# A change to a kernel

A Trainium2 kernel in raw Bass. Each change is traced through the code before it is run; then its result is given, and at the end why.

## The inputs

From the reference program:

~~~python
kernel_name = 'mk_gnn_preln_d1_gnn_r32_8086b9'
_drawn_inputs = setup_inputs
def setup_inputs(seed: int=0):
    np.random.seed(seed)
    _w = jnp.asarray
    def _rec_inputs():
        import jax
        import jax.numpy as jnp
        _gk = jax.random.key(seed)
        x = -0.000202 + 1 * jax.random.normal(jax.random.fold_in(_gk, 1), (50000, 128), jnp.float32)
        src = jax.random.randint(jax.random.fold_in(_gk, 2), (50000,), 0, 50000, jnp.int32)
        dst = jax.random.randint(jax.random.fold_in(_gk, 3), (50000,), 0, 50000, jnp.int32)
        _o = jnp.argsort(dst, stable=True)
        src = src[_o]
        dst = dst[_o]
        edge_attr_64 = 0.000155561 + 1.00019 * jax.random.normal(jax.random.fold_in(_gk, 11), (50000, 64), jnp.float32)
        return (x, src, dst, edge_attr_64)
    x, src, dst, edge_attr_64 = _rec_inputs()
    def _L0_gnn_setup():
        import jax, jax.numpy as jnp
        import numpy as np
        N_NODES, N_EDGES = (50000, 18750)
        NODE_DIM, EDGE_DIM = (128, 64)
        H, HD = (4, 32)
        key = jax.random.key(seed)
        k = jax.random.split(key, 6)
        node_features = jax.random.normal(k[0], (N_NODES, NODE_DIM), jnp.float32)
        edge_indices = jax.random.randint(k[1], (2, N_EDGES), 0, N_NODES, jnp.int32)
        edge_features = jax.random.normal(k[2], (N_EDGES, EDGE_DIM), jnp.float32)
        W_node = jax.random.normal(k[3], (H * HD, NODE_DIM), jnp.float32) / np.sqrt(NODE_DIM).astype(np.float32)
        W_edge = jax.random.normal(k[4], (H * HD, EDGE_DIM), jnp.float32) / np.sqrt(EDGE_DIM).astype(np.float32)
        a = jax.random.normal(k[5], (H, 3 * HD), jnp.float32)
        return {'node_features': node_features, 'edge_indices': edge_indices, 'edge_features': edge_features, 'W_node': W_node, 'W_edge': W_edge, 'a': a}
    _L0_gnn_all = _L0_gnn_setup()
    _L0_gnn_in = {k: v for k, v in _L0_gnn_all.items() if k in ('W_node', 'W_edge', 'a')}
    del _L0_gnn_all
    return {'x': x, 'src': src, 'dst': dst, 'edge_attr_64': edge_attr_64, 'L0_gnn_W_node': _L0_gnn_in['W_node'], 'L0_gnn_W_edge': _L0_gnn_in['W_edge'], 'L0_gnn_a': _L0_gnn_in['a']}
def setup_inputs(seed=0):
    import zlib
    import numpy as np
    out = dict(_drawn_inputs(seed))
    spreads = {}
    factors = {}
    for name, (base, spread) in spreads.items():
        noise = np.random.default_rng([zlib.crc32(name.encode()), seed]).standard_normal(out[name].shape)
        drawn = base * np.exp(spread * noise) if base else spread * noise
        out[name] = jnp.asarray(drawn.astype(out[name].dtype))
    for name, factor in factors.items():
        out[name] = (out[name] * factor).astype(out[name].dtype)
    return out
~~~

## The kernel

This version passes the check below. Parts that the changes do not touch are left out, as marked.

~~~python
import itertools
import concourse.bass as bass
from concourse import mybir
from contextlib import ExitStack
LOOP = 15
class Step:
    def __init__(self, turn, at):
        self.turn, self.at = turn, at
    def __add__(self, n):
        return Step(self.turn, self.at + n)
    def value(self, scale=1, plus=0):
        const = scale * self.at + plus
        return const if self.turn is None else self.turn * (LOOP * scale) + const
    def turns(self, ring, scale=1, plus=0):
        const = scale * (self.at // ring) + plus
        return const if self.turn is None else self.turn * (LOOP // ring * scale) + const
def general_path(nc, x, src, dst, edge, out, flag, w_h, w_tgt, w_edge, ident, ones, ring, banks):
    f32, i32 = mybir.dt.float32, mybir.dt.int32
    ALU, ACT, AX = mybir.AluOpType, mybir.ActivationFunctionType, mybir.AxisListType
    N, D = x.shape
    E, K = edge.shape
    H = w_tgt.shape[1]
    HD = D // H
    HC = D + H
    EPS = 1e-5
    NEWTON = 3
    GT = 125
    TILES = E // GT
    assert TILES * GT == E and N == E
    node_table = nc.dram_tensor("node_table_scratch", (N, HC + H), f32, kind="Internal").ap()
    max_table = nc.dram_tensor("max_table_scratch", (N, H), f32, kind="Internal").ap()
    sum_table = nc.dram_tensor("sum_table_scratch", (N, H + 1), f32, kind="Internal").ap()
    edge_scratch = nc.dram_tensor("edge_scratch", (E, K), f32, kind="Internal").ap()
    ctx = ExitStack()
    with ctx:
        used = 0
        def tile(width):
            nonlocal used
            used += width
            return ring[0:GT, used - width:used]
        def sem(name):
            return ctx.enter_context(nc.semaphore(name))
        rows, centred, squares, relu, relu_T = tile(D), tile(D), tile(D), tile(D), ring[0:D, 4 * D:4 * D + GT]
        used += D
        total, mean, square_sum, variance, rstd, root = (tile(1) for _ in range(6))
# ... lines 46 to 51 left out
        z_a, z_b, att, positive, tile_max, old_max, new_max = (tile(H) for _ in range(7))
# ... lines 53 to 71 left out
        def applies(engine):
            return engine.If(engine.value_load(flag[0:1, 0:1], min_val=0, max_val=1) < 1)
# ... lines 74 to 88 left out
                def load_ids(t, loaded):
                    here = bass.ds(t * GT, GT)
                    sp.dma_start(src_id, src[here].unsqueeze(1)).then_inc(loaded, 16)
                    sp.dma_start(dst_id, dst[here].unsqueeze(1)).then_inc(loaded, 16)
                    sp.dma_start(dst_ids, dst[here].unsqueeze(0).broadcast_to([GT, GT])).then_inc(loaded, 16)
                    return here
# ... lines 95 to 117 left out
            def gather(tile, table, ids, gathered):
                gp.indirect_dma_start(out=tile, out_offset=None, in_=table,
                                      in_offset=bass.IndirectOffsetOnAxis(ap=ids, axis=0)).then_inc(gathered, 16)
            def scatter(table, tile, ids, written):
                gp.indirect_dma_start(out=table, out_offset=bass.IndirectOffsetOnAxis(ap=ids, axis=0), in_=tile,
                                      in_offset=None).then_inc(written, 16)
# ... lines 124 to 153 left out
            def same_destination(t, steps, k):
                nc.vector.tensor_copy(dst_f, dst_id).then_inc(steps, 1)
                nc.vector.tensor_copy(dst_fs, dst_ids).then_inc(steps, 1)
                dve.wait_ge(steps, k(2))
                nc.vector.tensor_scalar(equal, dst_fs, dst_f, None, ALU.is_equal).then_inc(steps, 1)
# ... lines 159 to 254 left out
        def _(act):
            with applies(act):
                with act.Fori(0, TILES) as t:
                    act.wait_ge(b_diff, t + 1)
                    nc.scalar.activation(ex[:, 0:H], diff, ACT.Exp).then_inc(b_exp, 1)
                with act.Fori(0, TILES) as t:
                    act.wait_ge(c_gathered, t * (4 * 16) + 4 * 16)
                    nc.scalar.activation(em, dst_max, ACT.Exp, scale=-1.0).then_inc(c_exp, 1)
# ... lines 263 to 284 left out
def gat_layer(nc, x, src, dst, edge, w_node, w_edge, att, out):
    f32, i32, bf16 = mybir.dt.float32, mybir.dt.int32, mybir.dt.bfloat16
    ALU, ACT, AX = mybir.AluOpType, mybir.ActivationFunctionType, mybir.AxisListType
    N, D = x.shape
    E, K = edge.shape
    H = att.shape[0]
    HD = D // H
    EPS = 1e-5
    NEWTON = 3
    P = 128
    NT = 100
    UNITS = N // NT
    GU = 4
    STEPS = UNITS // GU
    GB = 5
    BU = GU * GB
    BATCHES = STEPS // GB
    UH = BU * H
    LONG = 3 * GB
    BR = LONG // GB
    SHORT = 3
    TURNED, MULTIPLIED, WEIGHED, SUMMED = 1, 2, 2 * GB + 1, 2 * GB + 2
    HC = D + H
    UC, UP = 4, UNITS // 4
    BL = 125
    NB = E // BL
    BP, BC = 100, NB // 100
    assert UNITS * NT == N and STEPS * GU == UNITS and BATCHES * GB == STEPS and NB * BL == E
    assert UC * UP == UNITS and BP * BC == NB and 2 * K == P and D == P and N == E
    start_scratch = nc.dram_tensor("window_start_scratch", (UNITS,), i32, kind="Internal").ap()
    flag_scratch = nc.dram_tensor("same_as_before_scratch", (UNITS, H, P + 1), f32, kind="Internal").ap()
    rel_scratch = nc.dram_tensor("relative_node_scratch", (UNITS * P,), bf16, kind="Internal").ap()
    ctx = ExitStack()
    with ctx:
        def sb(name, shape, dt=f32):
            return ctx.enter_context(nc.sbuf_tensor(name, shape, dt))
        def pb(name, shape, dt=f32):
            return ctx.enter_context(nc.psum_tensor(name, shape, dt))
        def sem(name):
            return ctx.enter_context(nc.semaphore(name))
        ident = sb("ident", [P, P])
        node_iota = sb("node_iota", [P, NT])
# ... lines 327 to 334 left out
        w_h = sb("w_h", [D, HC])
        w_tgt = sb("w_tgt", [D, H])
        w_edge2 = sb("w_edge2", [P, 2, H])
        dst_a = sb("dst_a", [BP, BC * BL], i32)
        pivot = sb("pivot", [BP, BC])
        below = sb("below", [UP, NB])
        block = sb("block", [UP, UC])
        block_i = sb("block_i", [UP, UC], i32)
        block_row = sb("block_row", [UP, UC, BL], i32)
        inblock = sb("inblock", [UP, UC])
        first = sb("first", [UP, UC])
        first_i = sb("first_i", [UP, UC], i32)
        dst_win = sb("dst_win", [UP, UC, P], i32)
        src_win = sb("src_win", [UP, UC, P], i32)
        src_winf = sb("src_winf", [UP, UC, P])
        dst_rel = sb("dst_rel", [UP, UC, P])
        same = sb("same", [UP, UC, P + 1])
        rel_bf = sb("rel_bf", [UP, UC, P], bf16)
        rel_col = sb("rel_col", [P, UNITS])
        src_col = sb("src_col", [P, UNITS], i32)
        starts = sb("starts", [1, UNITS], i32)
        idx = sb("idx", [P, BR, BU], i32)
        xs = sb("xs", [P, GB, GU, D])
        xn = sb("xn", [NT, BR, BU, D])
        hs = sb("hs", [P, BR, BU, HC])
        o = sb("o", [NT, GB, GU, D])
        mask = sb("mask", [P, BR, BU, NT])
        rel_row = sb("rel_row", [NT, GB, GU, P], bf16)
        maskT = sb("maskT", [NT, BR, BU, P], bf16)
        moments = sb("moments", [P, BR, BU, 2, 2, 3])
        wcol = sb("wcol", [P, BR, BU, H])
        rstd = sb("rstd", [P, BR, BU, 2])
        flags = sb("flags", [UH, BR, P + 1])
        early = hs[:, :, :, :].rearrange("p b u c -> p (b u c)")
        order = early[0:UP, 0:UC * (P - 1)].rearrange("p (c e) -> p c e", c=UC)
        inside = early[0:UP, UC * P:2 * UC * P]
        inversions = sb("inversions", [UP, 1])
        from_first = sb("from_first", [UP, 1])
        past_last = sb("past_last", [UP, 1])
# ... lines 374 to 390 left out
        z_src = sb("z_src", [P, BU, H])
        z_tgt = sb("z_tgt", [P, BU, H])
        z_a = sb("z_a", [P, BU, H])
        z_b = sb("z_b", [P, BU, H])
        z_l = sb("z_l", [P, BU, H])
# ... lines 396 to 415 left out
        p_out = pb("p_out", [P, GU, D])
        p_att = pb("p_att", [P, 512])
# ... lines 418 to 420 left out
        p_edge = p_att[:, 0:BR * UH].rearrange("p (b u h) -> p b u h", b=BR, u=BU)
        p_tgt = p_att[0:NT, BR * UH:(BR + 1) * UH].rearrange("p (u h) -> p u h", u=BU)
        p_z3 = p_z[:, 0:3 * UH].rearrange("p (u k h) -> p u k h", u=BU, k=3)
        pz_T = p_z[0:UH, 3 * UH:3 * UH + P]
# ... lines 425 to 446 left out
        h_done, h_sb, tgt_done, edge_done = sem("h_done"), sem("h_sb"), sem("tgt_done"), sem("edge_done")
        v_ready, sums_done, out_ready = sem("v_ready"), sem("sums_done"), sem("out_ready")
        gathers_begun = sem("gathers_begun")
        idx_ready, var4_ready, guess_ready, rstd_steps = sem("idx_ready"), sem("var4_ready"), sem("guess_ready"), sem("rstd_steps")
        tgt_steps, tgt3_ready, z3_done = sem("tgt_steps"), sem("tgt3_ready"), sem("z3_done")
        z_steps, z_ready, z_T, flag_steps = sem("z_steps"), sem("z_ready"), sem("z_T"), sem("flag_steps")
        max_steps, mseg_ready, diff_ready = sem("max_steps"), sem("mseg_ready"), sem("diff_ready")
        em_ready, ex_ready = sem("em_ready"), sem("ex_ready")
        sum_steps, wrow_ready, w_T, w_col = sem("sum_steps"), sem("wrow_ready"), sem("w_T"), sem("w_col")
        held_steps, held_ready, held_summed, holds_ready = (sem("held_steps"), sem("held_ready"), sem("held_summed"),
                                                            sem("holds_ready"))
        windows = ExitStack()
        windows_path = windows.enter_context(nc.Block())
        def pipeline(engine, step):
            head, last = SUMMED + LONG - 1, STEPS + SUMMED + 1
            turns = (STEPS - 1 - head) // LOOP
            for t in range(head):
                step(Step(None, t), t)
            with engine.Fori(0, turns) as turn:
                for t in range(head, head + LOOP):
                    step(Step(turn, t), t)
            for t in range(head + turns * LOOP, last):
                step(Step(None, t), t)
        def within(s, at_least=0):
            return s.turn is not None or at_least <= s.at < STEPS
        def wait(engine, semaphore, value):
            if not isinstance(value, int) or value > 0:
                engine.wait_ge(semaphore, value)
        def place(s):
            return (s.at // GB) % BR, slice(s.at % GB * GU, s.at % GB * GU + GU)
        @windows_path.sync
        def _(sp):
# ... lines 479 to 498 left out
            def load_nodes(s):
                b, us = place(s)
                wait(sp, sums_done, s.value(1, 1 - LONG))
                sp.dma_start(xn[:, b, us, :],
                             x[bass.ds(s.value(GU * NT), GU * NT), :].rearrange("(u n) d -> n u d", u=GU)
                             ).then_inc(node_loaded[s.at % LONG], 16)
            def load_edges(s):
                wait(sp, edge_T, s.value(1, 1 - GB))
                for u in range(GU):
                    start = sp.value_load(starts[0:1, bass.ds(s.value(GU, u), 1)], min_val=0, max_val=E - P)
                    sp.dma_start(ef[:, s.at % GB, u, :], edge[bass.ds(start, P), :]).then_inc(edge_loaded[s.at % GB], 16)
            def load_rows(s):
                wait(sp, maskT_ready, s.value(1, 1 - GB))
                sp.dma_start(rel_row[:, s.at % GB, :, :].rearrange("n u e -> n (u e)"),
                             rel_scratch[bass.ds(s.value(GU * P), GU * P)].unsqueeze(0).broadcast_to([NT, GU * P])
                             ).then_inc(rel_loaded[s.at % GB], 16)
            def load_flags(s):
                wait(sp, wrow_ready, s.turns(GB, 1, 1 - BR))
                sp.dma_start(flags[:, (s.at // GB) % BR, :],
                             flag_scratch[bass.ds(s.turns(GB, BU), BU), :, :].rearrange("u h e -> (u h) e")
                             ).then_inc(flags_loaded[(s.at // GB) % BR], 16)
            def step(t, at):
                for s in ([t, t + 1] if t.turn is None and at == 0 else []) + [t + 2]:
                    if within(s):
                        load_rows(s)
                        load_nodes(s)
                        load_edges(s)
                        if s.at % GB == 0:
                            load_flags(s)
                s = t + -SUMMED
                if within(s):
                    sp.wait_ge(out_ready, s.value(1, 1))
                    sp.dma_start(out[bass.ds(s.value(GU * NT), GU * NT), :].rearrange("(u n) d -> n u d", u=GU),
                                 o[:, s.at % GB, :, :]).then_inc(out_stored[s.at % GB], 16)
            pipeline(sp, step)
            for i in range(GB):
                sp.wait_ge(out_stored[i], 16 * len(range(i, STEPS, GB)))
        @windows_path.gpsimd
        def _(gp):
            nc.gpsimd.memset(ones[:, :], 1.0).then_inc(pool_const, 1)
            nc.gpsimd.iota(node_iota[:, :], pattern=[[1, NT]], base=0, channel_multiplier=0,
                           allow_small_or_imprecise_dtypes=True).then_inc(pool_const, 1)
            nc.gpsimd.iota(node_number[:, :], pattern=[[0, 1]], base=0, channel_multiplier=1,
                           allow_small_or_imprecise_dtypes=True).then_inc(pool_const, 1)
# ... lines 543 to 558 left out
            def gather(s):
                b, us = place(s)
                wait(gp, idx_ready, s.turns(GB, 1, 1))
                wait(gp, src_relu, s.value(1, 1 - GB))
                gp.sem_inc(gathers_begun, 1)
                for i, u in enumerate(range(us.start, us.stop)):
                    gp.indirect_dma_start(out=xs[:, s.at % GB, i, :], out_offset=None, in_=x,
                                          in_offset=bass.IndirectOffsetOnAxis(ap=idx[:, b, u:u + 1], axis=0)
                                          ).then_inc(src_gathered[s.at % GB], 16)
            def step(t, at):
                if t.turn is None and at == 0:
                    for k in range(3):
                        gather(t + k)
                if within(t + 3):
                    gather(t + 3)
            pipeline(gp, step)
        @windows_path.vector
        def _(dve):
# ... lines 577 to 643 left out
            def statistics(s, chain):
                b, us = place(s)
                dve.wait_ge(src_gathered[s.at % GB], s.turns(GB, 16 * GU, 16 * GU))
                flat = moments[:, b, :, :, :, :].rearrange("p u a c m -> p u a (c m)")
                for i, u in enumerate(range(us.start, us.stop)):
                    nc.vector.bn_stats(flat[:, u, 0, :], xs[:, s.at % GB, i, :]).then_inc(stats_raw, 1)
                    next(chain, None)
                dve.wait_ge(node_loaded[s.at % LONG], s.turns(LONG, 16, 16))
                for u in range(us.start, us.stop):
                    nc.vector.bn_stats(flat[0:NT, u, 1, :], xn[:, b, u, :]).then_inc(stats_raw, 1)
                    next(chain, None)
            def means(s):
                b, us = place(s)
                half = moments[:, b, us, :, :, :]
                wait(dve, node_relu, s.value(1, 1 - SHORT))
                dve.wait_ge(stats_raw, s.value(2 * GU, 2 * GU))
                nc.vector.scalar_tensor_tensor(negmean2[:, s.at % SHORT, :, :], half[:, :, :, 0, 1], -1.0, half[:, :, :, 1, 1],
                                               ALU.mult, ALU.subtract).then_inc(means_ready, 1)
            def masks(s, chain):
                b, us = place(s)
                wait(dve, sums_done, s.value(1, 1 - LONG))
                nc.vector.tensor_tensor(mask[:, b, us, :], node_iota[:, :].unsqueeze(1).broadcast_to([P, GU, NT]),
                                        rel_col[:, bass.ds(s.value(GU), GU)].unsqueeze(2).broadcast_to([P, GU, NT]),
                                        ALU.is_equal).then_inc(mask_ready, 1)
                next(chain, None)
                dve.wait_ge(rel_loaded[s.at % GB], s.turns(GB, 16, 16))
                wait(dve, z3_done, s.turns(GB, 1, 1 - BR))
                nc.vector.tensor_scalar(maskT[:, b, us, :], rel_row[:, s.at % GB, :, :], node_number[:, 0:1], None,
                                        ALU.is_equal).then_inc(maskT_ready, 1)
            def weigh(s):
                b, us = place(s)
                dve.wait_ge(w_col, s.turns(GB, 1, 1))
                wait(dve, sums_done, s.value(1, 1 - SHORT))
                nc.vector.tensor_tensor(v[:, s.at % SHORT, :, :].rearrange("p u (h j) -> p u h j", h=H),
                                        hs[:, b, us, 0:D].rearrange("p u (h j) -> p u h j", h=H),
                                        wcol[:, b, us, :].unsqueeze(3).broadcast_to([P, GU, H, HD]),
                                        ALU.mult).then_inc(v_ready, 1)
            def batch_of(s):
                return (s.at // GB) % BR, s.turns(GB)
            def variances(s):
                b, _ = batch_of(s)
                half = moments[:, b, :, :, :, :]
                k = lambda n: s.turns(GB, 4 + 3 * NEWTON, n)
                dve.wait_ge(means_ready, s.turns(GB, GB, GB))
                nc.vector.tensor_tensor(r4[:, :, :], half[:, :, :, 0, 1], half[:, :, :, 1, 1], ALU.subtract).then_inc(rstd_steps, 1)
                nc.vector.tensor_tensor(var4[:, :, :], half[:, :, :, 0, 2], half[:, :, :, 1, 2], ALU.add).then_inc(rstd_steps, 1)
                yield
                dve.wait_ge(rstd_steps, k(2))
                nc.vector.tensor_tensor(r4[:, :, :], r4[:, :, :], r4[:, :, :], ALU.mult).then_inc(rstd_steps, 1)
                nc.vector.tensor_scalar(var4[:, :, :], var4[:, :, :], 4.0 / D, 4.0 * EPS, ALU.mult, ALU.add).then_inc(rstd_steps, 1)
                yield
                dve.wait_ge(rstd_steps, k(4))
                nc.vector.tensor_tensor(var4[:, :, :], var4[:, :, :], r4[:, :, :], ALU.add).then_inc(var4_ready, 1)
                yield
                dve.wait_ge(var4_ready, s.turns(GB, 1, 1))
                nc.vector.tensor_scalar(rstd[:, b, :, :].bitcast(i32), var4[:, :, :].bitcast(i32), -0.5, float(0x5F3759DF),
                                        ALU.mult, ALU.add).then_inc(guess_ready, 1)
            def inverse_deviations(s):
                b, _ = batch_of(s)
                r = rstd[:, b, :, :]
                k = lambda n: s.turns(GB, 4 + 3 * NEWTON, n)
                dve.wait_ge(guess_ready, s.turns(GB, 1, 1))
                for i in range(NEWTON):
                    nc.vector.tensor_tensor(r4[:, :, :], r, r, ALU.mult).then_inc(rstd_steps, 1)
                    yield
                    dve.wait_ge(rstd_steps, k(5 + 3 * i))
                    nc.vector.scalar_tensor_tensor(r4[:, :, :], r4[:, :, :], -0.5, var4[:, :, :], ALU.mult, ALU.mult).then_inc(rstd_steps, 1)
                    yield
                    dve.wait_ge(rstd_steps, k(6 + 3 * i))
                    nc.vector.scalar_tensor_tensor(r, r4[:, :, :], 1.5, r, ALU.add, ALU.mult).then_inc(rstd_steps, 1)
                    yield
                    dve.wait_ge(rstd_steps, k(7 + 3 * i))
            def targets(s):
                b, _ = batch_of(s)
                dve.wait_ge(tgt_done, s.turns(GB, GB, GB))
                wait(dve, z3_done, s.turns(GB))
                k = lambda n: s.turns(GB, 5, n)
                nc.vector.tensor_tensor(tgt[:, :, :], p_tgt, rstd[0:NT, b, :, 1].unsqueeze(2).broadcast_to([NT, BU, H]),
                                        ALU.mult).then_inc(tgt_steps, 1)
                yield
                dve.wait_ge(tgt_steps, k(1))
                nc.vector.tensor_copy(tgt3[:, :, 0, :], tgt[:, :, :]).then_inc(tgt_steps, 1)
                yield
                dve.wait_ge(tgt_steps, k(2))
                nc.vector.tensor_tensor(tgt_rest[:, :, :], tgt[:, :, :], tgt3[:, :, 0, :], ALU.subtract).then_inc(tgt_steps, 1)
                yield
                dve.wait_ge(tgt_steps, k(3))
                nc.vector.tensor_copy(tgt3[:, :, 1, :], tgt_rest[:, :, :]).then_inc(tgt_steps, 1)
                yield
                dve.wait_ge(tgt_steps, k(4))
                nc.vector.tensor_tensor(tgt_rest2[:, :, :], tgt_rest[:, :, :], tgt3[:, :, 1, :], ALU.subtract).then_inc(tgt_steps, 1)
                yield
                dve.wait_ge(tgt_steps, k(5))
                nc.vector.tensor_copy(tgt3[:, :, 2, :], tgt_rest2[:, :, :]).then_inc(tgt3_ready, 1)
            def attention(s):
                b, _ = batch_of(s)
                k = lambda n: s.turns(GB, 4, n)
                dve.wait_ge(h_sb, s.turns(GB, GB, GB))
                nc.vector.tensor_tensor(z_src[:, :, :], hs[:, b, :, D:HC], rstd[:, b, :, 0].unsqueeze(2).broadcast_to([P, BU, H]),
                                        ALU.mult).then_inc(z_steps, 1)
                dve.wait_ge(edge_done, s.turns(GB, GB, GB))
                dve.wait_ge(z3_done, s.turns(GB, 1, 1))
                yield
                dve.wait_ge(z_steps, k(1))
                nc.vector.tensor_tensor(z_a[:, :, :], z_src[:, :, :], p_edge[:, b, :, :], ALU.add).then_inc(z_steps, 1)
                nc.vector.tensor_reduce(z_tgt[:, :, :], p_z3.rearrange("p u k h -> p u h k"), axis=AX.X, op=ALU.add).then_inc(z_steps, 1)
                yield
                dve.wait_ge(z_steps, k(3))
                nc.vector.tensor_tensor(z_b[:, :, :], z_a[:, :, :], z_tgt[:, :, :], ALU.add).then_inc(z_steps, 1)
                yield
                dve.wait_ge(z_steps, k(4))
                wait(dve, z_T, s.turns(GB))
                nc.vector.scalar_tensor_tensor(z_l[:, :, :], z_b[:, :, :], 0.2, z_b[:, :, :], ALU.mult, ALU.max).then_inc(z_ready, 1)
            def segments(s):
                b, _ = batch_of(s)
                dve.wait_ge(flags_loaded[b], s.turns(LONG, 16, 16))
                nc.vector.tensor_scalar(isend[:, :], flags[:, b, 1:P + 1], -1.0, 1.0, ALU.mult, ALU.add).then_inc(flag_steps, 1)
                nc.vector.tensor_tensor_scan(cfwd[:, :], flags[:, b, 0:P], ones[0:UH, :], 0.0, ALU.mult, ALU.add).then_inc(flag_steps, 1)
            def maxima(s):
                b, _ = batch_of(s)
                k = lambda n: s.turns(GB, 2, n)
                dve.wait_ge(z_T, s.turns(GB, 1, 1))
                nc.vector.tensor_tensor_scan(mfwd[:, :], flags[:, b, 0:P], pz_T, 0.0, ALU.mult, ALU.max).then_inc(max_steps, 1)
                yield
                dve.wait_ge(max_steps, k(1))
                dve.wait_ge(flag_steps, k(1))
                nc.vector.tensor_tensor(mend[:, :], mfwd[:, :], isend[:, :], ALU.mult).then_inc(max_steps, 1)
                yield
                dve.wait_ge(max_steps, k(2))
                wait(dve, em_ready, s.turns(GB))
                nc.vector.tensor_tensor_scan(mseg[:, ::-1], flags[:, b, 1:P + 1][:, ::-1], mend[:, ::-1], 0.0,
                                             ALU.mult, ALU.max).then_inc(mseg_ready, 1)
                yield
                dve.wait_ge(mseg_ready, s.turns(GB, 1, 1))
                wait(dve, ex_ready, s.turns(GB))
                nc.vector.tensor_tensor(diff[:, :], pz_T, mseg[:, :], ALU.subtract).then_inc(diff_ready, 1)
            def normalise(s):
                b, _ = batch_of(s)
                k = lambda n: s.turns(GB, 6, n)
                dve.wait_ge(ex_ready, s.turns(GB, 1, 1))
                nc.vector.tensor_tensor_scan(sfwd[:, :], flags[:, b, 0:P], ex[:, :], 0.0, ALU.mult, ALU.add).then_inc(sum_steps, 1)
                dve.wait_ge(em_ready, s.turns(GB, 1, 1))
                dve.wait_ge(flag_steps, s.turns(GB, 2, 2))
                nc.vector.scalar_tensor_tensor(rest[:, :], cfwd[:, :], float(E), em[:, :], ALU.subtract, ALU.mult).then_inc(sum_steps, 1)
                yield
                dve.wait_ge(sum_steps, k(2))
                nc.vector.tensor_tensor(den[:, :], sfwd[:, :], rest[:, :], ALU.subtract).then_inc(sum_steps, 1)
                yield
                dve.wait_ge(sum_steps, k(3))
                nc.vector.tensor_tensor(dend[:, :], den[:, :], isend[:, :], ALU.mult).then_inc(sum_steps, 1)
                yield
                dve.wait_ge(sum_steps, k(4))
                nc.vector.tensor_tensor_scan(dseg[:, ::-1], flags[:, b, 1:P + 1][:, ::-1], dend[:, ::-1], 0.0,
                                             ALU.mult, ALU.add).then_inc(sum_steps, 1)
                yield
                dve.wait_ge(sum_steps, k(5))
                nc.vector.reciprocal(rden[:, :], dseg[:, :]).then_inc(sum_steps, 1)
                yield
                dve.wait_ge(sum_steps, k(6))
                wait(dve, w_T, s.turns(GB))
                nc.vector.tensor_tensor(wrow[:, :], ex[:, :], rden[:, :], ALU.mult).then_inc(wrow_ready, 1)
            def weight_columns(s):
                b, _ = batch_of(s)
                dve.wait_ge(w_T, s.turns(GB, 1, 1))
                nc.vector.tensor_tensor(wcol[:, b, :, :], pw_c, rstd[:, b, :, 0].unsqueeze(2).broadcast_to([P, BU, H]),
                                        ALU.mult).then_inc(w_col, 1)
            def step(t, at):
                g = at % GB
                last_batch = t + -GB
                closing = at >= GB and within(last_batch + -g)
                ended = at >= 2 * GB and within(last_batch + -GB + -g)
                chain = iter(())
                if ended and g == 0:
                    chain = normalise(last_batch + -GB)
                if ended and g == 1:
                    weight_columns(last_batch + -GB)
                if closing and g == 1:
                    chain = inverse_deviations(last_batch)
                if closing and g == 3:
                    chain = attention(last_batch)
                if closing and g == 4:
                    chain = maxima(last_batch)
                if within(t):
                    statistics(t, chain)
                    means(t)
                    if g == 0 and at > 0 and within(t + GB):
                        nc.vector.tensor_copy(idx[:, (at // GB + 1) % BR, :],
                                              src_col[:, bass.ds(t.turns(GB, BU, BU), BU)]).then_inc(idx_ready, 1)
                    if g == GB - 1:
                        chain = itertools.chain(chain, variances(t))
                    if g == 1 and closing:
                        chain = itertools.chain(chain, targets(last_batch))
                    next(chain, None)
                    masks(t, chain)
                    next(chain, None)
                elif closing and g == 1:
                    chain = itertools.chain(chain, targets(last_batch))
                if closing and g == 2:
                    segments(last_batch)
                for _ in chain:
                    pass
                if within(t + -WEIGHED):
                    weigh(t + -WEIGHED)
            pipeline(dve, step)
        @windows_path.scalar
        def _(act):
            def relu_rows(s):
                b, us = place(s)
                act.wait_ge(means_ready, s.value(1, 1))
                wait(act, src_T, s.value(1, 1 - SHORT))
                for i, u in enumerate(range(us.start, us.stop)):
                    last = nc.scalar.activation(rs[:, s.at % SHORT, i, :], xs[:, s.at % GB, i, :], ACT.Relu, scale=2.0, bias=negmean2[:, s.at % SHORT, i, 0:1])
                last.then_inc(src_relu, 1)
                wait(act, node_T, s.value(1, 1 - SHORT))
                for i, u in enumerate(range(us.start, us.stop)):
                    last = nc.scalar.activation(rn[:, s.at % SHORT, i, :], xn[:, b, u, :], ACT.Relu, scale=2.0, bias=negmean2[0:NT, s.at % SHORT, i, 1:2])
                last.then_inc(node_relu, 1)
            def step(t, at):
                g = at % GB
                if at >= GB and within(t + -GB + -g) and g == 4:
                    act.wait_ge(mseg_ready, t.turns(GB))
                    wait(act, wrow_ready, t.turns(GB, 1, -1))
                    nc.scalar.activation(em[:, :], mseg[:, :], ACT.Exp, scale=-1.0).then_inc(em_ready, 1)
                    act.wait_ge(diff_ready, t.turns(GB))
                    nc.scalar.activation(ex[:, :], diff[:, :], ACT.Exp).then_inc(ex_ready, 1)
                if within(t):
                    relu_rows(t)
                s = t + -SUMMED
                if within(s):
                    act.wait_ge(sums_done, s.value(1, 1))
                    wait(act, out_stored[s.at % GB], s.turns(GB, 16))
                    nc.scalar.copy(o[:, s.at % GB, :, :], p_out[0:NT, :, :]).then_inc(out_ready, 1)
                s = t + -MULTIPLIED
                if within(s):
                    b, us = place(s)
                    act.wait_ge(h_done, s.value(1, 1))
                    wait(act, v_ready, s.value(1, 1 - LONG))
                    nc.scalar.copy(hs[:, b, us, :].rearrange("p (q u) c -> p q u c", q=2), ph).then_inc(h_sb, 1)
                s = t + -TURNED
                if within(s):
                    act.wait_ge(edge_T, s.value(1, 1))
                    wait(act, edge_done, s.value(1, 1 - SHORT))
                    nc.scalar.copy(efT[:, s.at % SHORT, :, :], pe_T).then_inc(edge_T_sb, 1)
                    act.wait_ge(src_T, s.value(1, 1))
                    wait(act, h_done, s.value(1, 1 - SHORT))
                    nc.scalar.copy(rsT[:, s.at % SHORT, :, :], p_src[:, :, :]).then_inc(src_T_sb, 1)
                    act.wait_ge(node_T, s.value(1, 1))
                    wait(act, tgt_done, s.value(1, 1 - SHORT))
                    nc.scalar.copy(rnT[:, s.at % SHORT, :, :], pn).then_inc(node_T_sb, 1)
            pipeline(act, step)
        @windows_path.tensor
        def _(pe):
# ... lines 896 to 913 left out
            for c in range(UC):
                last = nc.tensor.transpose(p_src[:, :, :].rearrange("p u e -> p (u e)")[:, c * UP:(c + 1) * UP],
                                           dst_rel[:, c, :], ident[0:UP, 0:UP])
            last.then_inc(rel_turned, 1)
            pe.wait_ge(held_ready, 1)
            nc.tensor.matmul(p_node[0:1, 0:1], held[:, :], ones[0:UP, 0:1], start=True, stop=True).then_inc(held_summed, 1)
            pe.wait_ge(w_ready, 4)
            pe.wait_ge(cols_ready, 2)
            pe.wait_ge(holds_ready, 1)
            def sums(s):
                b, us = place(s)
                wait(pe, out_ready, s.value())
                pe.wait_ge(node_loaded[s.at % LONG], s.turns(LONG, 16, 16))
                pe.wait_ge(v_ready, s.value(1, 1))
                for i, u in enumerate(range(us.start, us.stop)):
                    nc.tensor.matmul(p_out[0:NT, i, :], ident[0:NT, 0:NT], xn[:, b, u, :], start=True, stop=False)
                    last = nc.tensor.matmul(p_out[0:NT, i, :], mask[:, b, u, :], v[:, s.at % SHORT, i, :], start=False, stop=True)
                last.then_inc(sums_done, 1)
            def products(s):
                b, us = place(s)
                pe.wait_ge(src_T_sb, s.value(1, 1))
                wait(pe, h_sb, s.value())
                for i in range(GU):
                    last = nc.tensor.matmul(ph[:, i // 2, i % 2, :], rsT[:, s.at % SHORT, i, :], w_h[:, :], start=True, stop=True)
                last.then_inc(h_done, 1)
                pe.wait_ge(edge_T_sb, s.value(1, 1))
                wait(pe, tgt_steps, s.turns(GB, 5, -4))
                for q in range(2):
                    u = us.start + 2 * q
                    last = nc.tensor.matmul(p_edge[:, b, u:u + 2, :], efT[:, s.at % SHORT, q, :], w_edge2[:, :, :],
                                            start=True, stop=True)
                last.then_inc(edge_done, 1)
                pe.wait_ge(node_T_sb, s.value(1, 1))
                for i, u in enumerate(range(us.start, us.stop)):
                    last = nc.tensor.matmul(p_tgt[:, u, :], rnT[:, s.at % SHORT, i, :], w_tgt[:, :], start=True, stop=True)
                last.then_inc(tgt_done, 1)
            def transposes(s):
                b, us = place(s)
                pe.wait_ge(edge_loaded[s.at % GB], s.turns(GB, 16 * GU, 16 * GU))
                wait(pe, edge_T_sb, s.value())
                for q in range(2):
                    last = nc.tensor.transpose(pe_T[:, q, :], ef[:, s.at % GB, 2 * q:2 * q + 2, :].rearrange("p u k -> p (u k)"),
                                               ident[:, :])
                last.then_inc(edge_T, 1)
                pe.wait_ge(src_relu, s.value(1, 1))
                wait(pe, src_T_sb, s.value())
                for i in range(GU):
                    last = nc.tensor.transpose(p_src[:, i, :], rs[:, s.at % SHORT, i, :], ident[:, :])
                last.then_inc(src_T, 1)
                pe.wait_ge(node_relu, s.value(1, 1))
                wait(pe, node_T_sb, s.value())
                for i in range(GU):
                    last = nc.tensor.transpose(pn[:, i, :], rn[:, s.at % SHORT, i, :], ident[0:NT, 0:NT])
                last.then_inc(node_T, 1)
            def step(t, at):
                g = at % GB
                if within(t + -SUMMED):
                    sums(t + -SUMMED)
                batch = at >= GB and within(t + -GB + -g)
                b = (at // GB - 1) % BR
                if batch and g == 3:
                    pe.wait_ge(z_ready, t.turns(GB))
                    nc.tensor.transpose(pz_T, z_l[:, :, :].rearrange("p u h -> p (u h)"), ident[:, :]).then_inc(z_T, 1)
                if within(t + -MULTIPLIED):
                    products(t + -MULTIPLIED)
                if batch and g == 2:
                    pe.wait_ge(tgt3_ready, t.turns(GB))
                    pe.wait_ge(maskT_ready, t.turns(GB, GB))
                    wait(pe, w_col, t.turns(GB, 1, -1))
                    for u in range(BU):
                        last = nc.tensor.matmul(p_z3[:, u, :, :], maskT[:, b, u, :], tgt3[:, u, :, :], start=True, stop=True)
                    last.then_inc(z3_done, 1)
                if within(t + -TURNED):
                    transposes(t + -TURNED)
                if g == 0 and at >= 2 * GB and within(t + -2 * GB):
                    pe.wait_ge(wrow_ready, t.turns(GB, 1, -1))
                    nc.tensor.transpose(pw_c.rearrange("p u h -> p (u h)"), wrow[:, :], ident[0:UH, 0:UH]).then_inc(w_T, 1)
            pipeline(pe, step)
        windows.close()
        general_path(nc, x, src, dst, edge, out, windows_hold, w_h[:, :], w_tgt[:, :], w_edge2[:, 0, :], ident, ones,
                     hs[:, :, :, :].rearrange("p b u c -> p (b u c)"), (p_node, p_misc))
_INS = ['x', 'src', 'dst', 'edge_attr_64', 'L0_gnn_W_node', 'L0_gnn_W_edge', 'L0_gnn_a']
def kernel(**inputs):
# ... lines 997 to 1002 left out
    for name in _INS:
        a = _np.ascontiguousarray(inputs[name])
        arrays[f"in_{name}_dram"] = a
        args.append(nc.dram_tensor(f"in_{name}_dram", a.shape, _mybir.dt.from_np(a.dtype), kind="ExternalInput").ap())
    out = nc.dram_tensor("out_0_dram", arrays["in_x_dram"].shape, _mybir.dt.float32, kind="ExternalOutput").ap()
# ... lines 1008 to 1011 left out
~~~

## The check

Each version is built for the chip and then run in the instruction-level simulator with its race detector on. The run must end, and the outputs must be finite and agree with the reference within bounds. A version can fail by a data race, a semaphore race, a deadlock, NaN or inf, wrong values, a read of memory that it has not written, or a refusal by the build. The simulator fills memory that was never written with NaN and refuses most reads of bytes that still belong to an earlier tile.

## Change 1, to the kernel above

~~~diff
--- before.py
+++ after.py
@@ -1,4 +1,5 @@
 import itertools
+import numpy as np
 import concourse.bass as bass
 from concourse import mybir
 from contextlib import ExitStack
@@ -302,8 +303,10 @@
     UH = BU * H
     LONG = 3 * GB
     BR = LONG // GB
-    SHORT = 3
-    TURNED, MULTIPLIED, WEIGHED, SUMMED = 1, 2, 2 * GB + 1, 2 * GB + 2
+    SHORT = 5
+    TURNED, MULTIPLIED, WEIGHED, SUMMED = 1, 2, 2 * GB, 2 * GB + 1
+    COPIED, STORED = SUMMED + 1, SUMMED + 2
+    AHEAD = 3
     HC = D + H
     UC, UP = 4, UNITS // 4
     BL = 125
@@ -335,21 +338,12 @@
         w_h = sb("w_h", [D, HC])
         w_tgt = sb("w_tgt", [D, H])
         w_edge2 = sb("w_edge2", [P, 2, H])
-        dst_a = sb("dst_a", [BP, BC * BL], i32)
         pivot = sb("pivot", [BP, BC])
-        below = sb("below", [UP, NB])
         block = sb("block", [UP, UC])
         block_i = sb("block_i", [UP, UC], i32)
-        block_row = sb("block_row", [UP, UC, BL], i32)
         inblock = sb("inblock", [UP, UC])
         first = sb("first", [UP, UC])
         first_i = sb("first_i", [UP, UC], i32)
-        dst_win = sb("dst_win", [UP, UC, P], i32)
-        src_win = sb("src_win", [UP, UC, P], i32)
-        src_winf = sb("src_winf", [UP, UC, P])
-        dst_rel = sb("dst_rel", [UP, UC, P])
-        same = sb("same", [UP, UC, P + 1])
-        rel_bf = sb("rel_bf", [UP, UC, P], bf16)
         rel_col = sb("rel_col", [P, UNITS])
         src_col = sb("src_col", [P, UNITS], i32)
         starts = sb("starts", [1, UNITS], i32)
@@ -358,7 +352,7 @@
         xn = sb("xn", [NT, BR, BU, D])
         hs = sb("hs", [P, BR, BU, HC])
         o = sb("o", [NT, GB, GU, D])
-        mask = sb("mask", [P, BR, BU, NT])
+        mask = sb("mask", [P, SHORT, GU, NT])
         rel_row = sb("rel_row", [NT, GB, GU, P], bf16)
         maskT = sb("maskT", [NT, BR, BU, P], bf16)
         moments = sb("moments", [P, BR, BU, 2, 2, 3])
@@ -366,8 +360,24 @@
         rstd = sb("rstd", [P, BR, BU, 2])
         flags = sb("flags", [UH, BR, P + 1])
         early = hs[:, :, :, :].rearrange("p b u c -> p (b u c)")
-        order = early[0:UP, 0:UC * (P - 1)].rearrange("p (c e) -> p c e", c=UC)
-        inside = early[0:UP, UC * P:2 * UC * P]
+        early_used = 0
+        def early_table(shape, dt=f32):
+            nonlocal early_used
+            size = int(np.prod(shape[1:]))
+            flat = early[0:shape[0], early_used:early_used + size].bitcast(dt)[:, 0:size]
+            early_used += size
+            return flat if len(shape) == 2 else flat.rearrange("p (c e) -> p c e", c=shape[1])
+        dst_a = early_table([BP, BC * BL], i32)
+        below = early_table([UP, NB])
+        block_row = early_table([UP, UC, BL], i32)
+        dst_win = early_table([UP, UC, P], i32)
+        src_win = early_table([UP, UC, P], i32)
+        src_winf = early_table([UP, UC, P])
+        dst_rel = early_table([UP, UC, P])
+        same = early_table([UP, UC, P + 1])
+        rel_bf = early_table([UP, UC, P], bf16)
+        order = early_table([UP, UC, P - 1])
+        inside = early_table([UP, UC * P])
         inversions = sb("inversions", [UP, 1])
         from_first = sb("from_first", [UP, 1])
         past_last = sb("past_last", [UP, 1])
@@ -458,7 +468,7 @@
         windows = ExitStack()
         windows_path = windows.enter_context(nc.Block())
         def pipeline(engine, step):
-            head, last = SUMMED + LONG - 1, STEPS + SUMMED + 1
+            head, last = STORED + LONG - 1, STEPS + STORED
             turns = (STEPS - 1 - head) // LOOP
             for t in range(head):
                 step(Step(None, t), t)
@@ -518,14 +528,14 @@
                              flag_scratch[bass.ds(s.turns(GB, BU), BU), :, :].rearrange("u h e -> (u h) e")
                              ).then_inc(flags_loaded[(s.at // GB) % BR], 16)
             def step(t, at):
-                for s in ([t, t + 1] if t.turn is None and at == 0 else []) + [t + 2]:
+                for s in ([t + n for n in range(AHEAD)] if t.turn is None and at == 0 else []) + [t + AHEAD]:
                     if within(s):
                         load_rows(s)
                         load_nodes(s)
                         load_edges(s)
                         if s.at % GB == 0:
                             load_flags(s)
-                s = t + -SUMMED
+                s = t + -STORED
                 if within(s):
                     sp.wait_ge(out_ready, s.value(1, 1))
                     sp.dma_start(out[bass.ds(s.value(GU * NT), GU * NT), :].rearrange("(u n) d -> n u d", u=GU),
@@ -659,13 +669,14 @@
                 dve.wait_ge(stats_raw, s.value(2 * GU, 2 * GU))
                 nc.vector.scalar_tensor_tensor(negmean2[:, s.at % SHORT, :, :], half[:, :, :, 0, 1], -1.0, half[:, :, :, 1, 1],
                                                ALU.mult, ALU.subtract).then_inc(means_ready, 1)
-            def masks(s, chain):
+            def masks(s):
                 b, us = place(s)
-                wait(dve, sums_done, s.value(1, 1 - LONG))
-                nc.vector.tensor_tensor(mask[:, b, us, :], node_iota[:, :].unsqueeze(1).broadcast_to([P, GU, NT]),
+                wait(dve, sums_done, s.value(1, 1 - SHORT))
+                nc.vector.tensor_tensor(mask[:, s.at % SHORT, :, :], node_iota[:, :].unsqueeze(1).broadcast_to([P, GU, NT]),
                                         rel_col[:, bass.ds(s.value(GU), GU)].unsqueeze(2).broadcast_to([P, GU, NT]),
                                         ALU.is_equal).then_inc(mask_ready, 1)
-                next(chain, None)
+            def row_masks(s):
+                b, us = place(s)
                 dve.wait_ge(rel_loaded[s.at % GB], s.turns(GB, 16, 16))
                 wait(dve, z3_done, s.turns(GB, 1, 1 - BR))
                 nc.vector.tensor_scalar(maskT[:, b, us, :], rel_row[:, s.at % GB, :, :], node_number[:, 0:1], None,
@@ -720,9 +731,15 @@
                 k = lambda n: s.turns(GB, 5, n)
                 nc.vector.tensor_tensor(tgt[:, :, :], p_tgt, rstd[0:NT, b, :, 1].unsqueeze(2).broadcast_to([NT, BU, H]),
                                         ALU.mult).then_inc(tgt_steps, 1)
+                dve.wait_ge(h_sb, s.turns(GB, GB, GB))
+                nc.vector.tensor_tensor(z_src[:, :, :], hs[:, b, :, D:HC], rstd[:, b, :, 0].unsqueeze(2).broadcast_to([P, BU, H]),
+                                        ALU.mult).then_inc(z_steps, 1)
                 yield
                 dve.wait_ge(tgt_steps, k(1))
                 nc.vector.tensor_copy(tgt3[:, :, 0, :], tgt[:, :, :]).then_inc(tgt_steps, 1)
+                dve.wait_ge(edge_done, s.turns(GB, GB, GB))
+                dve.wait_ge(z_steps, s.turns(GB, 4, 1))
+                nc.vector.tensor_tensor(z_a[:, :, :], z_src[:, :, :], p_edge[:, b, :, :], ALU.add).then_inc(z_steps, 1)
                 yield
                 dve.wait_ge(tgt_steps, k(2))
                 nc.vector.tensor_tensor(tgt_rest[:, :, :], tgt[:, :, :], tgt3[:, :, 0, :], ALU.subtract).then_inc(tgt_steps, 1)
@@ -738,14 +755,7 @@
             def attention(s):
                 b, _ = batch_of(s)
                 k = lambda n: s.turns(GB, 4, n)
-                dve.wait_ge(h_sb, s.turns(GB, GB, GB))
-                nc.vector.tensor_tensor(z_src[:, :, :], hs[:, b, :, D:HC], rstd[:, b, :, 0].unsqueeze(2).broadcast_to([P, BU, H]),
-                                        ALU.mult).then_inc(z_steps, 1)
-                dve.wait_ge(edge_done, s.turns(GB, GB, GB))
                 dve.wait_ge(z3_done, s.turns(GB, 1, 1))
-                yield
-                dve.wait_ge(z_steps, k(1))
-                nc.vector.tensor_tensor(z_a[:, :, :], z_src[:, :, :], p_edge[:, b, :, :], ALU.add).then_inc(z_steps, 1)
                 nc.vector.tensor_reduce(z_tgt[:, :, :], p_z3.rearrange("p u k h -> p u h k"), axis=AX.X, op=ALU.add).then_inc(z_steps, 1)
                 yield
                 dve.wait_ge(z_steps, k(3))
@@ -814,15 +824,9 @@
                 ended = at >= 2 * GB and within(last_batch + -GB + -g)
                 chain = iter(())
                 if ended and g == 0:
-                    chain = normalise(last_batch + -GB)
-                if ended and g == 1:
                     weight_columns(last_batch + -GB)
-                if closing and g == 1:
-                    chain = inverse_deviations(last_batch)
-                if closing and g == 3:
-                    chain = attention(last_batch)
-                if closing and g == 4:
-                    chain = maxima(last_batch)
+                if closing and g != 1:
+                    chain = (inverse_deviations, None, attention, maxima, normalise)[g](last_batch)
                 if within(t):
                     statistics(t, chain)
                     means(t)
@@ -831,18 +835,19 @@
                                               src_col[:, bass.ds(t.turns(GB, BU, BU), BU)]).then_inc(idx_ready, 1)
                     if g == GB - 1:
                         chain = itertools.chain(chain, variances(t))
-                    if g == 1 and closing:
-                        chain = itertools.chain(chain, targets(last_batch))
+                    if closing and g == 1:
+                        chain = targets(last_batch)
                     next(chain, None)
-                    masks(t, chain)
+                    row_masks(t)
                     next(chain, None)
                 elif closing and g == 1:
-                    chain = itertools.chain(chain, targets(last_batch))
-                if closing and g == 2:
+                    chain = targets(last_batch)
+                if closing and g == 1:
                     segments(last_batch)
                 for _ in chain:
                     pass
                 if within(t + -WEIGHED):
+                    masks(t + -WEIGHED)
                     weigh(t + -WEIGHED)
             pipeline(dve, step)
         @windows_path.scalar
@@ -860,7 +865,7 @@
                 last.then_inc(node_relu, 1)
             def step(t, at):
                 g = at % GB
-                if at >= GB and within(t + -GB + -g) and g == 4:
+                if at >= GB and within(t + -GB + -g) and g == 3:
                     act.wait_ge(mseg_ready, t.turns(GB))
                     wait(act, wrow_ready, t.turns(GB, 1, -1))
                     nc.scalar.activation(em[:, :], mseg[:, :], ACT.Exp, scale=-1.0).then_inc(em_ready, 1)
@@ -868,7 +873,7 @@
                     nc.scalar.activation(ex[:, :], diff[:, :], ACT.Exp).then_inc(ex_ready, 1)
                 if within(t):
                     relu_rows(t)
-                s = t + -SUMMED
+                s = t + -COPIED
                 if within(s):
                     act.wait_ge(sums_done, s.value(1, 1))
                     wait(act, out_stored[s.at % GB], s.turns(GB, 16))
@@ -927,7 +932,7 @@
                 pe.wait_ge(v_ready, s.value(1, 1))
                 for i, u in enumerate(range(us.start, us.stop)):
                     nc.tensor.matmul(p_out[0:NT, i, :], ident[0:NT, 0:NT], xn[:, b, u, :], start=True, stop=False)
-                    last = nc.tensor.matmul(p_out[0:NT, i, :], mask[:, b, u, :], v[:, s.at % SHORT, i, :], start=False, stop=True)
+                    last = nc.tensor.matmul(p_out[0:NT, i, :], mask[:, s.at % SHORT, i, :], v[:, s.at % SHORT, i, :], start=False, stop=True)
                 last.then_inc(sums_done, 1)
             def products(s):
                 b, us = place(s)
@@ -938,6 +943,7 @@
                 last.then_inc(h_done, 1)
                 pe.wait_ge(edge_T_sb, s.value(1, 1))
                 wait(pe, tgt_steps, s.turns(GB, 5, -4))
+                wait(pe, z_steps, s.turns(GB, 4, -2))
                 for q in range(2):
                     u = us.start + 2 * q
                     last = nc.tensor.matmul(p_edge[:, b, u:u + 2, :], efT[:, s.at % SHORT, q, :], w_edge2[:, :, :],
@@ -967,15 +973,8 @@
                 last.then_inc(node_T, 1)
             def step(t, at):
                 g = at % GB
-                if within(t + -SUMMED):
-                    sums(t + -SUMMED)
                 batch = at >= GB and within(t + -GB + -g)
                 b = (at // GB - 1) % BR
-                if batch and g == 3:
-                    pe.wait_ge(z_ready, t.turns(GB))
-                    nc.tensor.transpose(pz_T, z_l[:, :, :].rearrange("p u h -> p (u h)"), ident[:, :]).then_inc(z_T, 1)
-                if within(t + -MULTIPLIED):
-                    products(t + -MULTIPLIED)
                 if batch and g == 2:
                     pe.wait_ge(tgt3_ready, t.turns(GB))
                     pe.wait_ge(maskT_ready, t.turns(GB, GB))
@@ -983,10 +982,17 @@
                     for u in range(BU):
                         last = nc.tensor.matmul(p_z3[:, u, :, :], maskT[:, b, u, :], tgt3[:, u, :, :], start=True, stop=True)
                     last.then_inc(z3_done, 1)
+                if within(t + -MULTIPLIED):
+                    products(t + -MULTIPLIED)
                 if within(t + -TURNED):
                     transposes(t + -TURNED)
-                if g == 0 and at >= 2 * GB and within(t + -2 * GB):
-                    pe.wait_ge(wrow_ready, t.turns(GB, 1, -1))
+                if within(t + -SUMMED):
+                    sums(t + -SUMMED)
+                if batch and g == 2:
+                    pe.wait_ge(z_ready, t.turns(GB))
+                    nc.tensor.transpose(pz_T, z_l[:, :, :].rearrange("p u h -> p (u h)"), ident[:, :]).then_inc(z_T, 1)
+                if batch and g == 4:
+                    pe.wait_ge(wrow_ready, t.turns(GB))
                     nc.tensor.transpose(pw_c.rearrange("p u h -> p (u h)"), wrow[:, :], ident[0:UH, 0:UH]).then_inc(w_T, 1)
             pipeline(pe, step)
         windows.close()
~~~

### Trace

1. The diff, hunk by hunk.
- `import numpy as np`: used by `early_table`.
- Constants: SHORT 3→5, WEIGHED 10, SUMMED 11, COPIED 12, STORED 13, AHEAD 3.
- Nine setup tiles (`dst_a` to `rel_bf`) become views of `hs`, next to `order` and `inside`.
- `mask` becomes [P, SHORT, GU, NT], slot `s.at % SHORT`.
- `pipeline`: new `head` and `last`.
- SP loads three steps ahead and stores at STORED.
- `masks` splits into `masks` (beside `weigh`; `sums_done`, `mask_ready`) and `row_masks`.
- `z_src` and `z_a` move from `attention` into `targets` (`z_steps`, `h_sb`, `edge_done`, `p_edge`).
- DVE chains: g=0 `inverse_deviations`, g=1 `targets` and `segments`, g=2 `attention`, g=3 `maxima`, g=4 `normalise`.
- ACT exponentials at g=3, `p_out` copy at COPIED.
- PE: a `z_steps` wait in `products`, and a reordered `step`.

2. Loop bounds. `head` = 13+14 = 27, `turns` = (124-27)//15 = 6, so the loop covers t = 27..116 and the tail 117..137. The last store has s = 137-13 = 124. SHORT, GB and LONG all divide LOOP = 15. At t=116 `t + GB` = 121 and `t + AHEAD` = 119 stay below 125. The bounds hold.

3. Space and views. `early` holds 3·20·132 = 7920 floats per partition. The tables take 500+400+500+4·512−512+512+516+512+508+512; item by item: 500, 400, 500, 512, 512, 512, 512, 516, 512, 508, 512 = 5496, below 7920 and disjoint. `mask` falls from 24000 to 8000 bytes, and about 15.6 KB of setup tiles go. The SHORT rings are declared in left-out lines; two more slots of `rs`, `rn`, `rsT`, `v` (2048 B), `rnT` and `efT` add about 21 KB against about 31 KB freed. No overflow.

4. Does the first `hs` write overtake an early table's reader? ACT's copy for s=0 writes `hs[:, 0, 0:4, :]` after `act.wait_ge(h_done, 1)`. PE reaches `products` only after `pe.wait_ge(cols_ready, 2)` and `pe.wait_ge(holds_ready, 1)`, which follow the `dst_rel` transposes. `same` (3448..3964) lies in batch slot 1, written from s=5; `load_flags` and `load_rows` read the scratches filled from `same` and `rel_bf`. The setup lines that wait on those DMAs are left out, so this place gives no verdict.

5. `mask` ring, write after read. `masks(s)` waits `sums_done >= s+1-5`, so `sums(s-5)`, the last reader of slot s%5, has completed. For s=7 the wait is 3, which is `sums(2)` on slot 2. Closed by that line.

6. `mask` ring, read after write. `sums` waits on `out_ready`, `node_loaded` and `pe.wait_ge(v_ready, s.value(1, 1))`, never on `mask_ready`. On DVE the order is now `masks(t-10)` writing `mask`, then directly `weigh(t-10)`, whose waits are `w_col` and `sums_done`, then the `v` write with `.then_inc(v_ready, 1)`. Does `v_ready` cover the mask write? The Trainium skill, "PSUM — Partial Sum Buffer", states that the VectorE queue is strict FIFO and that an engine-attached increment fires on completion of its instruction. The Trainium skill, "VectorE: DVE Perf Modes", warns that the next DVE op can read the tail of the previous op's output stale; that concerns a read at the next op's start, while PE reads here only after the whole following op has completed. A rule on completion order of two DVE ops: the Trainium skill does not say. No printed line waits on `mask_ready`. This is an exposure, not a certain fault.

7. `z_steps` counts. Batch n raises 4n+1 (`z_src`), 4n+2 (`z_a`), 4n+3 (`z_tgt`), 4n+4 (`z_b`). `z_a` waits 4n+1; `attention` waits `k(3)` and `k(4)`. For n=0: 1, 3, 4. In `products(s)` with m = s//5 the wait is 4m-2 = 4(m-1)+2, the `z_a` of batch m-1; for s=5 it is 2. That keeps PE's `p_edge` writes off the `p_att` bank while DVE reads it, as `tgt_steps >= 5m-4` does for `p_tgt`. The reverse side: `targets(n)` waits `tgt_done >= 5n+5`, after the batch's last `p_att` matmul. Rewrite of `z_src` and `z_a` for batch n+1 follows `dve.wait_ge(z_steps, k(4))` of batch n. `rstd` is complete through the last `k(7 + 3 * i)` wait at g=0. All ordered.

8. Cycles around batch 0, t = 5..10.
- DVE t=5 needs `guess_ready` 1, raised at t=4.
- DVE t=6: `means(6)`, then `tgt_done >= 5` (PE t=6, `products(4)`, needing ACT t=5's copies), then `h_sb >= 5` (ACT t=6, after `relu_rows(6)`, which needs `means(6)`, already issued). `edge_done >= 5` comes from the same `products(4)`.
- PE t=7: `tgt3_ready` 1 from DVE t=6, `maskT_ready >= 5` from DVE t=4. `products(5)` needs `z_steps` 2 from t=6. `transposes(6)` needs `relu_rows(6)`. `z_ready` 1 comes from DVE t=7, which waits only on `z3_done` 1.
- DVE t=8 `maxima` waits `z_T` 1; ACT t=8 waits `mseg_ready` 1 and `diff_ready` 1, both raised without ACT t=8.
- DVE t=9 `normalise` waits `ex_ready` and `em_ready` 1; PE t=9 ends on `wrow_ready` 1. DVE t=10 waits `w_T` 1, then `weigh(0)` waits `w_col` 1.
No cycle in this batch.

9. Middle trip, t=37 (g=2). PE waits `w_col >= 6`, raised at DVE t=35. `sums(26)` waits `out_ready >= 26`, the copy of s=25 at ACT t=37. ACT t=37 first runs `relu_rows(37)`: `means_ready` 38 from DVE t=37, which needs `z3_done` from the head of PE t=37, and `src_T >= 33`. The copy waits `sums_done >= 26` (PE t=36) and the store of s=20 (SP t=33). ACT's later wait `h_done >= 36` is `products(35)`, ahead of `sums(26)`. It resolves.

10. SP at step t loads s = t+3: `maskT_ready >= t-1` (DVE t-2), `sums_done >= t-11` (PE t-1), `edge_T >= t-1` (PE t-1), `out_ready >= t-12` (ACT t-1). Those steps need loads issued at SP t-4 or earlier. `load_flags(15)` at t=12 waits `wrow_ready` 1 from DVE t=9.

11. Single buffers under the new order. `segments(n+1)` at g=1 rewrites `isend` and `cfwd`; `normalise(n)` read them and passed `sum_steps` `k(6)`. `flag_steps` waits 2n+1 and 2n+2 match. ACT rewrites `em` and `ex` after `wrow_ready >= n`. `wrow` waits `w_T >= n`. `p_z3` writes wait `w_col >= n`, after all DVE reads of batch n-1 in `p_z`; the `pz_T` write follows `z_ready`. The `pw_c` write follows `wrow_ready`, after `diff` read `pz_T`. `wcol` slot b is rewritten three batches on, after `v_ready`, `sums_done` waits on DVE. Each has its wait.

12. Tail. Batch 24 runs at t = 125..129 with `within(t)` false; chains drain in `for _ in chain`. `weight_columns` at t=130, `weigh(124)` at 134, `sums(124)` at 135, copy 136, store 137. Final waits of 16·25 per `out_stored[i]` match.

13. Weighing. No certain fault appears; counts, cycles and bounds close. The riskiest new access is PE's read of `mask` in `sums`, ordered by `pe.wait_ge(v_ready, s.value(1, 1))` from the next instruction on the FIFO DVE queue. Next are the early tables inside `hs`, guarded by `cols_ready` and `holds_ready` plus left-out lines. A data race at either is possible; a pass is the likelier forecast.

Verdict before the run: it passes the check (chance of passing: 62 in 100).

### Result

The version passed the check.

## Why change 1 passed

A near version failed with a data race:

~~~text
PsumBankConflict: PSUM bank conflict (core 0): PE WRITE(p_att) and the earlier DVE READ(p_att) both use PSUM bank 7, partitions 0-31, and nothing orders them: the earlier instruction is DVE instruction #142 and engine PE is only synchronized with DVE instructions through #135.
Prior Instruction I-4976 : DVE TensorTensor wait:S[z_steps]>=1 out=[dt.float32@z_a_set:[[80, 128], [1, 80]]] in=[dt.float32@z_src_set:[[80, 128], [1, 80]], dt.float32@p_att_set:[[512, 128], [1, 80]]] op=AluOpType.add  update:S[z_steps]++1
[cut]
~~~

From that version to this one (the hunks that bear on the fault; 2 others are left out):

~~~diff
--- before.py
+++ after.py
@@ -732,7 +732,13 @@
                 nc.vector.tensor_tensor(tgt[:, :, :], p_tgt, rstd[0:NT, b, :, 1].unsqueeze(2).broadcast_to([NT, BU, H]),
                                         ALU.mult).then_inc(tgt_steps, 1)
+                dve.wait_ge(h_sb, s.turns(GB, GB, GB))
+                nc.vector.tensor_tensor(z_src[:, :, :], hs[:, b, :, D:HC], rstd[:, b, :, 0].unsqueeze(2).broadcast_to([P, BU, H]),
+                                        ALU.mult).then_inc(z_steps, 1)
                 yield
                 dve.wait_ge(tgt_steps, k(1))
                 nc.vector.tensor_copy(tgt3[:, :, 0, :], tgt[:, :, :]).then_inc(tgt_steps, 1)
+                dve.wait_ge(edge_done, s.turns(GB, GB, GB))
+                dve.wait_ge(z_steps, s.turns(GB, 4, 1))
+                nc.vector.tensor_tensor(z_a[:, :, :], z_src[:, :, :], p_edge[:, b, :, :], ALU.add).then_inc(z_steps, 1)
                 yield
                 dve.wait_ge(tgt_steps, k(2))
@@ -750,12 +756,5 @@
                 b, _ = batch_of(s)
                 k = lambda n: s.turns(GB, 4, n)
-                dve.wait_ge(h_sb, s.turns(GB, GB, GB))
-                nc.vector.tensor_tensor(z_src[:, :, :], hs[:, b, :, D:HC], rstd[:, b, :, 0].unsqueeze(2).broadcast_to([P, BU, H]),
-                                        ALU.mult).then_inc(z_steps, 1)
-                dve.wait_ge(edge_done, s.turns(GB, GB, GB))
                 dve.wait_ge(z3_done, s.turns(GB, 1, 1))
-                yield
-                dve.wait_ge(z_steps, k(1))
-                nc.vector.tensor_tensor(z_a[:, :, :], z_src[:, :, :], p_edge[:, b, :, :], ALU.add).then_inc(z_steps, 1)
                 nc.vector.tensor_reduce(z_tgt[:, :, :], p_z3.rearrange("p u k h -> p u h k"), axis=AX.X, op=ALU.add).then_inc(z_steps, 1)
                 yield
@@ -941,4 +944,5 @@
                 pe.wait_ge(edge_T_sb, s.value(1, 1))
                 wait(pe, tgt_steps, s.turns(GB, 5, -4))
+                wait(pe, z_steps, s.turns(GB, 4, -2))
                 for q in range(2):
                     u = us.start + 2 * q
~~~

The weak place is `p_att`. At [P, 512] fp32 it is one 2 KiB bank, holding `p_edge` and `p_tgt`. The deciding rule comes from the Trainium skill, "PSUM — Partial Sum Buffer": two engines on one bank × quadrant collide even on disjoint columns. The message applies the same rule to bank 7.

In the near version, `z_a` read `p_edge[:, b, :, :]` inside `attention`. The printed `z_steps>=1` marks batch 0, at t=7 in the schedule printed for this version. PE at t=7 runs `products(5)`, whose own only DVE wait before the `p_att` matmuls was `tgt_steps >= 1`, raised before `z_a`; the `tgt3_ready` and `maskT_ready` waits at the head of that step are raised before `z_a` too. The PE write is likely that step's `p_edge` matmul into slot 1; the message does not name it.

The original kernel was safe through PE's order. `products(5)` came before the `z3_done` matmuls that `z_a` waited on, and `products(6)` came after `pe.wait_ge(z_ready, t.turns(GB))`. The reordered `step` puts `products(5)` after the `z3_done` matmuls and ahead of the `z_ready` wait, so neither guard covers it; `products(6)` still follows that wait.

This version moves `z_a` into `targets` and adds `wait(pe, z_steps, s.turns(GB, 4, -2))`. For s=5 the value is 2, the increment of batch 0's `z_a`. In the other direction, `dve.wait_ge(tgt_done, s.turns(GB, GB, GB))` holds DVE's reads until the batch's last `p_att` matmul completes. The added wait without the move was not run.

The trace in hindsight. Step 7 decided it, tying `z_steps >= 4m-2` to the `p_att` bank, though step 13 ranked `mask` riskier.

Step 3: "about 15.6 KB of setup tiles" is false; the nine take 16880 bytes, so 32880 are freed, not "about 31 KB".

Step 8: "waits only on `z3_done` 1" is false; `z_ready` 1 also follows `src_gathered[2] >= 128` and `z_steps` 3 and 4.

Step 11 lists `v_ready` among the waits on DVE, but no printed DVE line waits on it: DVE raises `v_ready`, PE waits on it in `sums`, and DVE waits on `sums_done`.

Step 3's ring sizes were guessed from left-out lines, and step 4 rested on left-out setup. The pass settles both for the check. It also shows the simulator accepting `v_ready` as cover for the `mask` write of step 6, which settles nothing on the chip.

To carry over. When a change reorders PE's step or shifts a DVE chain in raw Bass, list every DVE read of each PSUM bank shared by several views. For each read, find the semaphore value that keeps PE's next write to any column of that bank behind it, since the old guard may have been PE's program order around an unrelated wait.
